# A change to a kernel

A Trainium2 kernel in raw Bass. Each change is traced through the code before it is run; then its result is given, and at the end why.

## The inputs

From the reference program:

~~~python
kernel_name = 'mk_vit_tower_cls_d2_tok_img512_r4_858d69'
~~~

The reference program's inputs, by name, type and shape:

~~~text
x: float32 [4, 3, 224, 224]
cls_tok: float32 [1, 1, 128]
L0_tok_W: float32 [128, 48]
L0_tok_b: float32 [128]
L0_tok_cls: float32 [1, 1, 128]
L0_attn_ln_g: float32 [128]
L0_attn_ln_b: float32 [128]
L0_attn_W_in: float32 [512, 128]
L0_attn_conv_w: float32 [256, 1, 4]
L0_attn_conv_b: float32 [256]
L0_attn_W_B: float32 [16, 256]
L0_attn_W_C: float32 [16, 256]
L0_attn_W_dt: float32 [256, 256]
L0_attn_b_dt: float32 [256]
L0_attn_log_A: float32 [256, 16]
L0_attn_W_out: float32 [128, 256]
L0_ffn_Wr: float32 [128, 8]
L0_ffn_W1: float32 [8, 128, 512]
L0_ffn_b1: float32 [8, 512]
L0_ffn_W2: float32 [8, 512, 128]
L0_ffn_b2: float32 [8, 128]
L1_attn_w_qkv: float32 [384, 128]
L1_attn_w_proj: float32 [128, 128]
L1_attn_b_proj: float32 [128]
L1_ffn_ln_scale: float32 [128]
L1_ffn_ln_bias: float32 [128]
L1_ffn_shared_in_w: float32 [512, 128]
L1_ffn_shared_out_w: float32 [128, 256]
L1_ffn_shared_out_b: float32 [128]
L1_ffn_expert_in_w: float32 [512, 128]
L1_ffn_expert_out_weight: float32 [8, 128, 256]
L1_ffn_expert_out_bias: float32 [8, 128]
L1_ffn_group_gate_w: float32 [2, 128]
L1_ffn_expert_gate_w: float32 [8, 128]
L1_ffn_group_bias: float32 [2]
L1_ffn_expert_bias: float32 [8]
~~~

## The kernel

This version passes the check below. Parts that the changes do not touch are left out, as marked.

~~~python
from contextlib import ExitStack
import numpy as np
import concourse.bass as bass
from concourse import mybir
from concourse.alu_op_type import AluOpType as ALU
F32 = mybir.dt.float32
BF16 = mybir.dt.bfloat16
I32 = mybir.dt.int32
U32 = mybir.dt.uint32
ACT = mybir.ActivationFunctionType
AX = mybir.AxisListType
ds = bass.ds
P = 128
BATCH = 4
D = 128
DI = 256
NS = 16
KC = 4
PV = 48
NPATCH = 3136
T = NPATCH + 2
NTOK = BATCH * T
W = 448
W0 = W + 2
# ... lines 25 to 29 left out
RPI = 3200
# ... lines 31 to 46 left out
class Chunk:
    def __init__(self, i):
        self.i, self.image, self.c = i, i // NCH, i % NCH
        self.first = self.c == 0
        self.w = W0 if self.first else W
        self.at = 0 if self.first else 2 + W * self.c
        self.slot = i % 2
        self.w_before = W0 if self.c == 1 else W
# ... lines 55 to 61 left out
        for use, bank, kind in WORK_ORDER:
# ... lines 63 to 125 left out
def phase_a(nc, ctx, mem, a, h_rows, n_rows, logits, progs):
# ... lines 127 to 141 left out
    btok, cls2, gain, bias = cols[:, 0:1], cols[:, 1:3], cols[:, 3:4], cols[:, 4:5]
# ... lines 143 to 147 left out
    zero_rows = sb("zero_rows", [RB - T, D])
    least = sb("least", [E0, NLG - NTOK])
    eps_cols = sb("eps_cols", [P, 2])
# ... lines 151 to 154 left out
    h0 = sb("h0", [P, W0])
    sq = sb("sq", [P, W0])
    l1, l12 = sb("l1", [P, W0]), sb("l12", [P, W0])
    n1 = sb("n1", [P, W0])
    u = sb("u", [P, W0])
    xn = sb("xn", [P, KC - 1 + W0])
    xm = sb("xm", [P, 2, W0])
    bcr = sb("bcr", [P, W0])
    cf = sb("cf", [P, W0])
    spx = sb("spx", [P, 2, W0])
    spe = sb("spe", [P, 2, W0])
    spl = sb("spl", [P, 2, W0])
    yt = sb("yt", [P, 2, W0])
    hn = [sb(f"hn{s}", [P, W0]) for s in range(2)]
    sz = [sb(f"sz{s}", [P, 2, W0]) for s in range(2)]
    dt = [sb(f"dt{s}", [P, 2, W0]) for s in range(2)]
    dtx = [sb(f"dtx{s}", [P, 2, W0]) for s in range(2)]
    bc = [sb(f"bc{s}", [P, W0], BF16) for s in range(2)]
    dbx = sb("dbx", [P, DBX_RING, 2, W0])
    h = sb("h", [P, NS, 2, W0])
    hc = sb("hc", [P, HC_RING, 2, W0])
    cs = sb("cs", [P, C_RING, W0])
    yz = sb("yz", [P, 2, W0])
    h1 = sb("h1", [P, W0])
    sq2 = sb("sq2", [P, W0])
    l2 = sb("l2", [P, W0])
    n2 = sb("n2", [P, W0])
    lg = sb("lg", [E0, W0])
# ... lines 183 to 188 left out
    c_rows = [nc.dram_tensor(f"c_rows{s}", [NS, W0], F32, kind="Internal").ap() for s in range(2)]
# ... lines 190 to 192 left out
    s_free = [sem(f"free{i}") for i in range(2)]
# ... lines 194 to 204 left out
    def tile_of(use, g):
        return work[nth[use, g.i][0]]
    def result(eng, use, g):
        bank, n = nth[use, g.i]
        eng.wait_ge(s_full[bank], n + 1)
        return s_free[bank]
    def taken(eng, use, g):
        bank, n = nth[use, g.i]
        eng.wait_ge(s_free[bank], n + 1)
    def sync(sp):
# ... lines 215 to 227 left out
        def store_rows(g, tile, rows, done):
            base = g.image * RB
            if g.first:
                sp.dma_start(rows[base + T:base + T + SHIFT, :], tile[0:SHIFT, 0:D]).then_inc(done, 16)
# ... lines 232 to 239 left out
        for rows in (h_rows, n_rows):
            for b in range(BATCH):
                sp.dma_start(rows[b * RB + T + SHIFT:(b + 1) * RB + SHIFT, :], zero_rows[:]).then_inc(s_end, 16)
            sp.dma_start(rows[0:SHIFT, :], zero_rows[0:SHIFT, :]).then_inc(s_end, 16)
        sp.dma_start(logits[:, NTOK:NLG], least[:]).then_inc(s_end, 16)
        for q, p, r in turns:
            if p and p.i + 1 < NTURN:
                if p.i >= 1:
                    taken(sp, "tok", chunk(p.i - 1))
# ... lines 249 to 254 left out
            if r:
                taken(sp, "trh", r)
# ... lines 257 to 260 left out
            if r:
                taken(sp, "logit", r)
                sp.dma_start(logits[:, r.image * T + r.at:r.image * T + r.at + r.w], lg[:, 0:r.w]).then_inc(s_lg_out, 16)
                taken(sp, "trn", r)
                store_rows(r, tn, n_rows, s_tn_out)
    def tensor(pe):
# ... lines 267 to 277 left out
        def add(g, n):
# ... lines 279 to 287 left out
        def turn(use, g, src):
            begin(use, g)
            o = tile_of(use, g)
# ... lines 291 to 297 left out
        for q, p, r in turns:
            for n in range(NS):
# ... lines 300 to 303 left out
                if q and n >= 2:
                    add(q, n - 2)
                if r and n < 2:
                    add(r, NS - 2 + n)
                if p:
# ... lines 309 to 313 left out
                    if n == 1:
                        taken(pe, "tok", p)
# ... lines 316 to 330 left out
                    if n == 7:
                        taken(pe, "xm1", p)
# ... lines 333 to 343 left out
                if r:
# ... lines 345 to 352 left out
                    if n == 8:
                        taken(pe, "out", r)
# ... lines 355 to 360 left out
                    if n == 12:
                        taken(pe, "cen2", r)
# ... lines 363 to 366 left out
    def scalar(act):
# ... lines 368 to 370 left out
        act.activation(neg_a[:], log_a, ACT.Exp).then_inc(s_neg_a, 1)
        act.copy(xn[:, 0:KC - 1], zeros[:]).then_inc(s_tail, 1)
        def decay(g, n):
# ... lines 374 to 376 left out
            for d in range(2):
                k = g.i * 2 * NS + 2 * n + d
                need(act, s_scan, k + 1 - DA_RING)
                act.activation(da[:, k % DA_RING, 0:g.w], dt[g.slot][:, d, 0:g.w], ACT.Exp,
                               scale=neg_a[:, d * NS + n:d * NS + n + 1]).then_inc(s_da, 1)
        for q, p, r in turns:
            for n in range(NS):
# ... lines 384 to 387 left out
                if p:
                    w = p.w
                    if n == 0:
                        need(act, s_hn, p.i)
                        if p.first:
                            act.copy(h0[:, 0:2], cls2)
                        free = result(act, "tok", p)
                        act.activation(h0[:, w - W:w], tile_of("tok", p)[:, w - W:w], ACT.Identity, bias=btok
                                       ).then_inc(free, 1)
                    if n == 1:
                        result(act, "cen", p)
                        act.activation(sq[:, 0:w], tile_of("cen", p)[:, 0:w], ACT.Square).then_inc(s_sq, 1)
                    if n == 2:
                        free = result(act, "var", p)
                        v = tile_of("var", p)[:, 0:w]
                        if p.i:
                            taken(act, "cen", chunk(p.i - 1))
                        act.activation(l1[:, 0:w], v, ACT.Ln, bias=eps_cols[:, 0:1]).then_inc(s_l1, 1)
                        act.activation(l12[:, 0:w], v, ACT.Ln, bias=eps_cols[:, 1:2]).then_inc(free, 1)
                        act.wait_ge(s_l1, p.i + 1)
                        act.activation(l1[:, 0:w], l1[:, 0:w], ACT.Exp, scale=-0.5).then_inc(s_r1, 1)
                        taken(act, "var", p)
                        act.activation(l12[:, 0:w], l12[:, 0:w], ACT.Exp, scale=-0.5).then_inc(s_r12, 1)
                    if n == 4:
                        taken(act, "cen", p)
                        act.wait_ge(s_tail, p.i + 1)
                        act.activation(xn[:, KC - 1:KC - 1 + w], u[:, 0:w], ACT.Identity, scale=gain, bias=bias
                                       ).then_inc(s_xn, 1)
                    if n == 6:
# ... lines 417 to 419 left out
                        for d in range(2):
                            free = result(act, f"xm{d}", p)
                            act.activation(xm[:, d, 0:w], tile_of(f"xm{d}", p)[:, 0:w], ACT.Silu,
                                           bias=conv_b[:, d:d + 1]).then_inc(free, 1)
                        for d in range(2):
                            free = result(act, f"z{d}", p)
                            act.activation(sz[p.slot][:, d, 0:w], tile_of(f"z{d}", p)[:, 0:w], ACT.Silu
                                           ).then_inc(free, 1)
                        act.preload_act_table_set("natural_log_exp_and_others")
                    if n == 7:
                        act.copy(xn[:, 0:KC - 1], zeros[:] if p.c == NCH - 1 else xn[:, w:w + KC - 1]).then_inc(s_tail, 1)
                        result(act, "bc", p)
                        need(act, s_c_rows, 16 * p.i)
                        act.copy(cf[32:32 + NS, 0:w], tile_of("bc", p)[32:32 + NS, 0:w]).then_inc(s_cf, 1)
                        act.copy(bc[p.slot][:, 0:w], tile_of("bc", p)[:, 0:w]).then_inc(s_bch, 1)
                    if n in (7, 8):
                        d = n - 7
                        free = result(act, f"dt{d}", p)
                        need(act, s_dt, p.i)
                        act.activation(spx[:, d, 0:w], tile_of(f"dt{d}", p)[:, 0:w], ACT.Identity,
                                       bias=dt_b[:, d:d + 1]).then_inc(free, 1)
                    if n == 8:
                        taken(act, "bc", p)
                        act.copy(bc[p.slot][64:128, 0:w], bcr[64:128, 0:w]).then_inc(s_bcm, 1)
                    if n == 9:
                        for d in range(2):
                            taken(act, f"dt{d}", p)
                        act.activation(spe[:, :, 0:w], spx[:, :, 0:w], ACT.Abs).then_inc(s_abs, 1)
                        act.wait_ge(s_abs, p.i + 1)
                        act.activation(spe[:, :, 0:w], spe[:, :, 0:w], ACT.Exp, scale=-1.0).then_inc(s_spe, 1)
                    if n == 10:
                        act.wait_ge(s_spe, p.i + 1)
                        act.activation(spl[:, :, 0:w], spe[:, :, 0:w], ACT.Ln, bias=1.0).then_inc(s_spl, 1)
                if r:
                    w = r.w
                    if n == 3:
                        free = result(act, "out", r)
                        act.copy(h1[:, 0:w], tile_of("out", r)[:, 0:w]).then_inc(free, 1)
                    if n == 8:
                        result(act, "cen2", r)
                        act.activation(sq2[:, 0:w], tile_of("cen2", r)[:, 0:w], ACT.Square).then_inc(s_sq2, 1)
                    if n == 10:
                        free = result(act, "var2", r)
                        act.activation(l2[:, 0:w], tile_of("var2", r)[:, 0:w], ACT.Ln, bias=eps_cols[:, 0:1]
                                       ).then_inc(free, 1)
                        taken(act, "var2", r)
                        act.activation(l2[:, 0:w], l2[:, 0:w], ACT.Exp, scale=-0.5).then_inc(s_r2, 1)
                    for use, at, dst, done, outs in (("trh", 11, th, s_th_out, r.outs_before),
                                                     ("logit", 13, lg, s_lg_out, r.i),
                                                     ("trn", 14, tn, s_tn_out, r.outs_before)):
                        if n == at:
                            free = result(act, use, r)
                            need(act, done, 16 * outs)
                            m, wide = (E0, w) if use == "logit" else (TT, NT * D)
                            src = tile_of(use, r)
                            if m == TT and r.cut > TT:
                                act.copy(dst[0:r.cut, 0:D], src[0:r.cut, 0:D])
                                act.copy(dst[0:m, D:wide], src[0:m, D:wide]).then_inc(free, 1)
                            else:
                                act.copy(dst[0:m, 0:wide], src[0:m, 0:wide]).then_inc(free, 1)
    def vector(dve):
# ... lines 481 to 483 left out
        dve.memset(eps_cols[:, 0:1], EPS)
        dve.memset(eps_cols[:, 1:2], EPS * EPS / (1 + EPS))
        dve.memset(zeros[:], 0.0).then_inc(s_const, 1)
        dve.wait_ge(s_weights, 16 * N_WEIGHTS)
        dve.tensor_scalar(cen_w[:], ident[:], -1.0 / D, None, ALU.add)
# ... lines 489 to 500 left out
        def scan(g, n, d):
# ... lines 502 to 508 left out
            dve.tensor_tensor_scan(h[:, n, d, 0:g.w], da[:, (g.i * 2 * NS + k) % DA_RING, 0:g.w],
                                   dbx[:, (g.i * NS + n) % DBX_RING, d, 0:g.w], state, ALU.mult, ALU.add).then_inc(s_scan, 1)
        for q, p, r in turns:
            for n in range(NS):
# ... lines 513 to 522 left out
                if p:
                    w = p.w
                    if n == 3:
                        x = tile_of("cen", p)[:, 0:w]
# ... lines 527 to 533 left out
                    if n == 8:
                        dve.wait_ge(s_bch, p.i + 1)
                        dve.tensor_tensor(bcr[64:128, 0:w], tile_of("bc", p)[64:128, 0:w], bc[p.slot][64:128, 0:w],
# ... lines 537 to 541 left out
                    if n == 10:
                        dve.wait_ge(s_spe, p.i + 1)
                        need(dve, s_spm, p.i)
                        dve.tensor_scalar(yt[:, :, 0:w], spe[:, :, 0:w], 1.0, None, ALU.add).then_inc(s_spu, 1)
                    if n == 12:
                        dve.wait_ge(s_spm, p.i + 1)
                        dve.scalar_tensor_tensor(out=dt[p.slot][:, :, 0:w], in0=spx[:, :, 0:w], scalar=0.0,
                                                 in1=spl[:, :, 0:w], op0=ALU.max, op1=ALU.add).then_inc(s_dt, 1)
                if q:
                    scan(q, n, 1)
                if p and n == 10:
                    dve.wait_ge(s_spu, p.i + 1)
                    dve.scalar_tensor_tensor(out=yt[:, :, 0:p.w], in0=yt[:, :, 0:p.w], scalar=-1.0,
                                             in1=spe[:, :, 0:p.w], op0=ALU.add, op1=ALU.subtract).then_inc(s_spd, 1)
                if r and n == 11:
                    dve.wait_ge(s_r2, r.i + 1)
                    dve.tensor_tensor(n2[:, 0:r.w], tile_of("cen2", r)[:, 0:r.w], l2[:, 0:r.w], ALU.mult
                                      ).then_inc(s_free[nth["cen2", r.i][0]], 1)
    def gpsimd(pool):
        for q, p, r in turns:
            for n in range(NS):
# ... lines 563 to 571 left out
                if p:
                    w = p.w
                    if n == 3:
                        pool.wait_ge(s_n1, p.i + 1)
                        if r:
                            result(pool, "out", r)
                        pool.tensor_tensor(hn[p.slot][:, 0:w], h0[:, 0:w], n1[:, 0:w], ALU.add).then_inc(s_hn, 1)
# ... lines 579 to 592 left out
    progs.update(after_a=after_a, a_sync=sync, a_scalar=scalar, a_vector=vector, a_gpsimd=gpsimd, a_tensor=tensor)
def phase_b(nc, ctx, mem, a, h_rows, n_rows, logits, after_a, progs):
# ... lines 595 to 622 left out
    before = sb("before", [P, P])
# ... lines 624 to 675 left out
    def vector(dve):
        after_a(dve)
        count = [0]
        def do(i):
            count[0] += 1
            i.then_inc(s_dve, 1)
            dve.wait_ge(s_dve, count[0])
# ... lines 683 to 699 left out
        do(dve.tensor_scalar(tmp[:], x[:], 0.0, 0.0, ALU.is_ge, ALU.add, accum_out=small[:, 3:4]))
# ... lines 701 to 703 left out
        do(dve.tensor_scalar(smalli[:, 0:1], small[:, 6:7], -1.0, None, ALU.add))
# ... lines 705 to 710 left out
        with dve.Fori(0, SEARCH_STEPS) as r:
# ... lines 712 to 717 left out
            for k in range(3):
                dve.tensor_scalar(counted[k][:], x[:], trial[:, k:k + 1].bitcast(F32), 0.0, ALU.is_ge, ALU.add,
# ... lines 720 to 729 left out
        do(dve.tensor_scalar(gt[:], x[:], thr, 0.0, ALU.is_gt, ALU.add, accum_out=small[:, 3:4]))
        do(dve.tensor_scalar(eq[:], x[:], thr, None, ALU.is_equal))
        do(dve.tensor_tensor_scan(rank[:], ones[:], eq[:], 0.0, ALU.mult, ALU.add))
# ... lines 733 to 736 left out
        do(dve.tensor_tensor(small[:, 9:10], p_small[:, 130:131], small[:, 8:9], ALU.add))
        do(dve.tensor_scalar(rank[:], rank[:], small[:, 9:10], float(CAP), ALU.add, ALU.is_le))
        do(dve.tensor_tensor(eq[:], eq[:], rank[:], ALU.mult))
        do(dve.tensor_tensor(gt[:], gt[:], eq[:], ALU.add))
        do(dve.tensor_copy(chosen[:], gt[:]))
        do(dve.tensor_tensor_scan(rank[:], ones[:], gt[:], 0.0, ALU.mult, ALU.add))
# ... lines 743 to 745 left out
        do(dve.tensor_scalar(place[:], rank[:], p_small[:, 131:132], None, ALU.add))
# ... lines 747 to 790 left out
    def scalar(act):
        act.wait_ge(s_dve, progs["n_negmax"])
        act.activation(tmp_a[:], x[:], ACT.Exp, bias=small[:, 1:2], accum_out=small[:, 2:3]).then_inc(s_act, 1)
        act.preload_act_table_set("gelu_and_others")
        with act.Fori(0, E0 // 2) as j:
            for s in range(2):
                e = j * 2 + s
                act.wait_ge(s_w[s], j * 64 + 64)
                for half in range(2):
                    for f in range(FT):
                        g = half * FT + f
                        act.wait_ge(s_hid_mm, e * 2 * FT + (g + 1))
                        act.activation(hid[:, f, half * 512:half * 512 + 512], p_h[f % 2][:], ACT.Gelu,
                                       bias=b1[s][:, f:f + 1]).then_inc(s_hid, 1)
                act.wait_ge(s_mine, e * 2 + 2)
                act.wait_ge(s_logit, e + 1)
                act.activation(wexp[s][:], p_l[:, 0:TILES], ACT.Exp, bias=mine[s][:, 1:2]).then_inc(s_wexp, 1)
# ... lines 808 to 861 left out
    def gpsimd(pool):
# ... lines 863 to 868 left out
        def scatter(e, s):
            need(pool, s_scatter, e * 16 * TILES)
            for i in range(TILES):
                pool.wait_ge(s_og, e * TILES + (i + 3))
                pool.indirect_dma_start(h_rows[:, :], bass.IndirectOffsetOnAxis(ap=idx[s][:, i:i + 1], axis=0),
                                        og[s][i][:], None, compute_op=ALU.add).then_inc(s_scatter, 16)
        gather(0, 0)
        for e in range(E0):
            if e + 1 < E0:
                gather(e + 1, (e + 1) % 2)
            scatter(e, e % 2)
    progs.update(b_sync=sync, b_scalar=scalar, b_vector=vector, b_gpsimd=gpsimd, b_tensor=tensor)
    return lambda eng: eng.wait_ge(s_scatter, 16 * TILES * E0)
GT = 4
GW = GT * P
NG = BATCH * RPI // GW
NH, DH = 8, 16
E1, EG = 8, 4
# ... lines 887 to 896 stand in the diff
def group_turns():
    for b in range(-4, NG):
        yield [b + k if 0 <= b + k < NG else None for k in range(5)]
def bank_table():
    nth, done = {}, {}
    for turn in group_turns():
        at = dict(zip(STAGES, turn))
        for use, bank, stage in BANK_ORDER:
            c = at[stage]
            if c is not None:
# ... lines 907 to 909 left out
def phase_c(nc, ctx, mem, a, h_rows, out, after_b, progs):
# ... lines 911 to 927 left out
    eps_cols = sb("eps_cols", [P, 2])
    picks = sb("picks", [P, E1])
    sel_e = sb("sel_e", [P, E1, P], BF16)
    earlier = sb("earlier", [P, GT, EG, EG])
    later = sb("later", [P, GT, EG, EG])
    x = [sb(f"x{s}", [P, GT, D]) for s in range(3)]
    stats, mv = sb("stats", [P, GT, 6]), sb("mv", [P, GT, 2])
    marker = sb("marker", [1, 1])
    lnv, rstd, shift = (sb(n, [P, GT]) for n in ("lnv", "rstd", "shift"))
    n3 = sb("n3", [P, GT, D])
    nt = sb("nt", [P, GW])
# ... lines 939 to 948 left out
    sq, lv, u = (sb(n, [P, GW]) for n in ("sq", "lv", "u"))
    h3 = [sb(f"h3{s}", [P, GW]) for s in range(3)]
    fl = [sb(f"fl{s}", [P, GW]) for s in range(2)]
    act_half = [sb(f"act_half{i}", [P, GW]) for i in range(2)]
    hid = [sb(f"hid{s}", [P, 4, GW]) for s in range(2)]
    cc = sb("cc", [P, GT, P])
    c_t = sb("c_t", [E1 + 1, GW])
    c_b = sb("c_b", [P, GW], BF16)
    sc = sb("sc", [P, SC_RING, 2, GW])
    res = [sb(f"res{s}", [P, GW]) for s in range(2)]
    heads = [nc.dram_tensor(f"heads{s}", [P, 8, GT * 16], F32, kind="Internal").ap() for s in range(2)]
    banks = {n: ps("p_" + n, [P, 512]) for n in ("T", "R", "M", "W0", "W1", "ACC", "CB0", "CB1")}
    route = banks["R"]
# ... lines 962 to 986 left out
    s_heads, s_dealt, s_res = ([sem(f"{n}{s}") for s in range(2)] for n in ("heads", "dealt", "res"))
    s_full = {n: sem("full_" + n) for n in banks}
    s_free = {n: sem("free_" + n) for n in banks}
    s_stats, s_mv, s_lnv, s_rstd, s_shift, s_n3 = map(sem, ("stats", "mv", "lnv", "rstd", "shift", "n3"))
# ... lines 991 to 993 left out
    s_route, s_gexp, s_c_b, s_c_r, s_c_m, s_comb, s_ex = map(
        sem, ("route", "gexp", "c_b", "c_r", "c_m", "comb", "ex"))
    LOADS = 13
    R_DIF, R_END = 8, 24
    nth = bank_table()
    turns = list(group_turns())
    def result(eng, use, c):
        bank, n = nth[use, c]
        eng.wait_ge(s_full[bank], n + 1)
        return s_free[bank]
    def taken(eng, use, c):
        bank, n = nth[use, c]
        eng.wait_ge(s_free[bank], n + 1)
# ... lines 1007 to 1012 stand in the diff
                          (earlier, "earlier"), (later, "later"), (picks, "picks_e")):
            sp.dma_start(dst[:], a[name]).then_inc(s_in, 16)
        sp.dma_start(gate_b[:], a["gate_b"].rearrange("o n -> (o n)").partition_broadcast(P)).then_inc(s_in, 16)
        for X, U, N, A, L in turns:
            if L is not None:
                if L >= 3:
# ... lines 1019 to 1024 stand in the diff
                sp.dma_start(heads[s], ot[:]).then_inc(s_heads[s], 16)
                sp.wait_ge(s_heads[s], k * 16)
# ... lines 1027 to 1035 stand in the diff
        def begin(use, c):
            bank, n = nth[use, c]
            need(pe, s_free[bank], n)
            return banks[bank]
        def end(use, c, mm):
            mm.then_inc(s_full[nth[use, c][0]], 1)
        pe.wait_ge(s_in, 16 * LOADS)
        pe.wait_ge(s_const, 2)
        for X, U, N, A, L in turns:
            def up(m):
                if U is not None:
                    if m == 0:
                        pe.wait_ge(s_fl, U + 1)
                    p = begin(f"up{m}", U)
                    end(f"up{m}", U, pe.matmul(p[:], w_up[:, m * P:(m + 1) * P], fl[U % 2][:], start=True, stop=True))
            def turn_n3():
                if A is not None:
                    p = begin("n3", A)
                    pe.wait_ge(s_n3, A + 1)
                    for j in range(GT):
                        mm = pe.transpose(p[:, j * P:(j + 1) * P], n3[:, j, :], ident[:])
                    end("n3", A, mm)
            def gates():
                if U is not None:
                    p = begin("gates", U)
                    for j in range(GT):
                        mm = pe.matmul(p[:, j * 16:j * 16 + NGATE], fl[U % 2][:, j * P:(j + 1) * P], w_gate[:],
                                       start=True, stop=True)
                    end("gates", U, mm)
            def turn_choice():
                if X is not None:
                    p = begin("trans", X)
                    pe.wait_ge(s_comb, X + 1)
                    for j in range(GT):
                        mm = pe.transpose(p[0:NC, j * P:(j + 1) * P], cc[:, j, 0:NC], ident[:])
                    end("trans", X, mm)
            def qkv_mm(j):
                if A is not None:
                    p = begin(f"qkv{j}", A)
                    taken(pe, "n3", A)
# ... lines 1076 to 1084 left out
            def shared():
                if X is not None:
                    p = begin("acc", X)
# ... lines 1088 to 1091 left out
            def spread(e):
                if X is not None:
                    p = begin(f"cb{e}", X)
                    if e == 0:
                        taken(pe, "trans", X)
                    end(f"cb{e}", X, pe.matmul(p[:], sel_e[0:NC, e, :], c_b[0:NC, :], start=True, stop=True))
            def expert(e):
                if X is not None:
                    k = X * E1 + e
                    taken(pe, f"cb{e}", X)
                    p = tile_of("acc", X)
# ... lines 1103 to 1105 left out
                    if e == E1 - 1:
                        end("acc", X, mm)
# ... lines 1108 to 1118 left out
                                       stop=(j == GT - 1), skip_group_check=True)
                    end("proj", N, mm)
            def center():
                if N is not None:
                    p = begin("cen", N)
                    end("cen", N, pe.matmul(p[:], cen_w[:], h3[N % 3][:], start=True, stop=True))
            def variance():
                if N is not None:
                    p = begin("var", N)
                    pe.wait_ge(s_sq, N + 1)
                    end("var", N, pe.matmul(p[:], mean_w[:], sq[:], start=True, stop=True))
# ... lines 1130 to 1151 stand in the diff
            spread(3)
            project()
            expert(2)
            spread(4)
            center()
            expert(3)
            spread(5)
            expert(4)
            spread(6)
            variance()
# ... lines 1162 to 1165 left out
    def scalar(act):
# ... lines 1167 to 1169 left out
        for X, U, N, A, L in turns:
            def silu(i):
                if U is not None:
                    free = result(act, f"up{2 * i}", U)
                    if i >= 2:
                        taken(act, f"up{2 * i - 3}", U)
                    act.activation(act_half[i % 2][:], tile_of(f"up{2 * i}", U)[:], ACT.Silu).then_inc(free, 1)
            def qkv_copy(j):
                if A is not None:
                    free = result(act, f"qkv{j}", A)
                    need(act, s_pv, A * GT)
                    act.copy(qkv[:, j, :], tile_of(f"qkv{j}", A)[:, 0:3 * D]).then_inc(free, 1)
            if A is not None:
# ... lines 1183 to 1188 stand in the diff
                if X:
# ... lines 1190 to 1215 stand in the diff
            if N is not None:
                free = result(act, "proj", N)
# ... lines 1218 to 1228 stand in the diff
            if L is not None:
                act.wait_ge(s_shift, L + 1)
                if L:
                    result(act, "n3", L - 1)
                for j in range(GT):
                    i = act.activation(n3[:, j, :], x[L % 3][:, j, :], ACT.Identity, scale=rstd[:, j:j + 1],
                                       bias=shift[:, j:j + 1])
                i.then_inc(s_n3, 1)
            if N is not None:
                free = result(act, "var", N)
                act.activation(lv[:], tile_of("var", N)[:], ACT.Ln, bias=eps_cols[:, 1:2]).then_inc(free, 1)
                taken(act, "var", N)
                act.activation(lv[:], lv[:], ACT.Exp, scale=-0.5).then_inc(s_r12, 1)
                taken(act, "cen", N)
                act.activation(fl[N % 2][:], u[:], ACT.Identity, scale=cols[:, 1:2], bias=cols[:, 2:3]
                               ).then_inc(s_fl, 1)
                act.preload_act_table_set("silu_and_others")
    def vector(dve):
        dve.memset(mean_w[:], 1.0 / D)
        dve.memset(eps_cols[:, 0:1], EPS)
        dve.memset(cc[:], 0.0)
        dve.memset(eps_cols[:, 1:2], EPS * EPS / (1 + EPS)).then_inc(s_const, 1)
        dve.wait_ge(s_const, 1)
        dve.memset(cc[:, :, E1:E1 + 1], 1.0)
        dve.wait_ge(s_in, 16 * LOADS)
        dve.tensor_scalar(cen_w[:], ident[:], -1.0 / D, None, ALU.add)
        dve.tensor_copy(sel_e[:], picks[:].unsqueeze(2).to_broadcast([P, E1, P])).then_inc(s_const, 1)
        wide = [P, GT, EG]
# ... lines 1257 to 1268 stand in the diff
                    for j in range(GT):
                        i = dve.bn_stats(stats[:, j, :], x[L % 3][:, j, :])
                    i.then_inc(s_stats, 1)
                    dve.wait_ge(s_stats, L + 1)
                    dve.memset(marker[:], 0.0)
                    for j in range(GT):
                        i = dve.bn_aggr(mv[:, j, :], stats[:, j, :])
                    i.then_inc(s_mv, 1)
            def less_mean():
                if L is not None:
                    dve.wait_ge(s_rstd, L + 1)
                    dve.wait_ge(s_mv, L + 1)
                    need(dve, s_n3, L)
                    dve.scalar_tensor_tensor(out=shift[:], in0=mv[:, :, 0], scalar=-1.0, in1=rstd[:], op0=ALU.mult,
                                             op1=ALU.mult).then_inc(s_shift, 1)
            def hidden(i):
                if U is not None:
                    taken(dve, f"up{2 * i}", U)
                    free = result(dve, f"up{2 * i + 1}", U)
                    dve.tensor_tensor(hid[U % 2][:, i, :], act_half[i % 2][:], tile_of(f"up{2 * i + 1}", U)[:], ALU.mult
                                      ).then_inc(free, 1)
            def split_mid():
                if X is not None:
                    dve.wait_ge(s_c_b, 2 * X + 2)
                    p = tile_of("trans", X)
                    dve.tensor_tensor(p[64:NC, :], p[64:NC, :], c_b[64:NC, :], ALU.subtract).then_inc(s_c_r, 1)
            def split_low():
                if X is not None:
                    dve.wait_ge(s_c_m, X + 1)
                    dve.tensor_tensor(c_b[96:NC, :], tile_of("trans", X)[96:NC, :], c_b[96:NC, :], ALU.subtract
                                      ).then_inc(s_free["M"], 1)
            def scale(e):
                if X is not None:
                    k = X * E1 + e
                    free = result(dve, f"cb{e}", X)
                    if k >= SC_RING:
                        old = k - SC_RING
                        if old % E1 == E1 - 1:
                            result(dve, "acc", old // E1)
                        else:
                            dve.wait_ge(s_ex, old // E1 * (E1 - 1) + old % E1 + 1)
# ... lines 1310 to 1321 stand in the diff
                    dve.tensor_reduce(score[:, j * NH:(j + 1) * NH, :],
                                      prod[j][:].rearrange("p (h g d) -> p h g d", h=NH, g=NH), AX.X, ALU.add
                                      ).then_inc(s_score, 1)
            def less_top():
                if A is not None:
                    dve.wait_ge(s_score, A * GT + GT)
                    dve.tensor_reduce(top[:], score[:], AX.X, ALU.max).then_inc(s_top, 1)
                    dve.wait_ge(s_top, A + 1)
                    dve.tensor_tensor(score[:], score[:], top[:].unsqueeze(2).to_broadcast(heads2), ALU.subtract
                                      ).then_inc(s_dif, 1)
            def probs():
                less_mean()
                if A is not None:
                    dve.wait_ge(s_exp, A + 1)
                    dve.tensor_reduce(denom[:], expo[:], AX.X, ALU.add).then_inc(s_den, 1)
# ... lines 1337 to 1341 left out
            def sum_values(c, j):
                if c is not None:
                    dve.wait_ge(s_pv, c * GT + (j + 1))
                    if c:
                        result(dve, "o", c - 1)
                    dve.tensor_reduce(o[:, j, :], prod[j][:].rearrange("p (h g) -> p h g", g=NH), AX.X, ALU.add
                                      ).then_inc(s_o, 1)
            def rescale():
                if N is not None:
                    dve.wait_ge(s_r12, N + 1)
# ... lines 1352 to 1357 stand in the diff
                dve.tensor_tensor(gate[:], raw[:, :, 0:NGATE], gate_b[:].unsqueeze(1).to_broadcast([P, GT, NGATE]),
                                  ALU.add).then_inc(free, 1)
                taken(dve, "gates", U)
                do(dve.tensor_tensor(in1, gate[:, :, 1:2], gate0, ALU.is_gt))
                do(dve.tensor_scalar(in0, in1, -1.0, 1.0, ALU.mult, ALU.add))
                do(dve.tensor_tensor(ea, gate[:, :, 2:2 + EG], in0.to_broadcast(wide), ALU.mult))
                do(dve.tensor_tensor(eb[:], gate[:, :, 2 + EG:2 + 2 * EG], in1.to_broadcast(wide), ALU.mult))
                do(dve.tensor_tensor(eown[:], ea, eb[:], ALU.add))
# ... lines 1366 to 1372 stand in the diff
                do(dve.tensor_tensor(ep[:], eexp[:], by_sum, ALU.mult))
                do(dve.tensor_tensor(ep_p, eexp[:], by_sum, ALU.mult))
                other = ep[:].unsqueeze(2).to_broadcast(square)
                own = ep_p.unsqueeze(3).to_broadcast(square)
                do(dve.tensor_tensor(ge, other, own, ALU.is_ge))
                do(dve.tensor_tensor(gtt, other, own, ALU.is_gt))
                do(dve.tensor_tensor(ge, ge, earlier[:], ALU.mult))
                do(dve.tensor_tensor(gts[:], gtt, later[:], ALU.mult))
                do(dve.tensor_tensor(ge, ge, gts[:], ALU.add))
                do(dve.tensor_reduce(rank, ge, AX.X, ALU.add))
                do(dve.tensor_scalar(sel[:], rank, 2.0, None, ALU.is_lt))
                do(dve.tensor_tensor(etop[:], ep_p, sel[:], ALU.mult))
                do(dve.tensor_reduce(tsum, etop[:], AX.X, ALU.add))
# ... lines 1386 to 1430 stand in the diff
                taken(pool, f"qkv{j}", A)
                need(pool, s_o, A * GT + (j + 1 - GT))
                q, k = qkv[:, j, 0:D], qkv[:, j, D:2 * D]
                pool.tensor_tensor(prod[j][:].rearrange("p (h g d) -> p h g d", h=NH, g=NH),
                                   q.rearrange("p (h d) -> p h d", d=DH).unsqueeze(2).to_broadcast([P, NH, NH, DH]),
                                   k.rearrange("p (g d) -> p g d", d=DH).unsqueeze(1).to_broadcast([P, NH, NH, DH]),
                                   ALU.mult).then_inc(s_qk, 1)
            for j in range(GT) if A is not None else ():
                pool.wait_ge(s_prob, A + 1)
                v = qkv[:, j, 2 * D:3 * D]
# ... lines 1441 to 1444 left out
    progs.update(c_sync=sync, c_scalar=scalar, c_vector=vector, c_gpsimd=gpsimd, c_tensor=tensor)
def lay_out(i):
# ... lines 1447 to 1451 left out
    wbc = halves(np.concatenate([wb, z, wc, z, wb, z, wb, z], 0).T)
    cols = np.concatenate([
        f["L0_tok_b"][:, None], f["cls_tok"].reshape(D, 1), f["L0_tok_cls"].reshape(D, 1),
        f["L0_attn_ln_g"][:, None], f["L0_attn_ln_b"][:, None], f["L0_attn_conv_b"].reshape(2, P).T,
        f["L0_attn_b_dt"].reshape(2, P).T, halves(f["L0_attn_log_A"]).reshape(P, 2 * NS)], 1)
# ... lines 1457 to 1459 left out
    m = {"patches": x, "wtok": f["L0_tok_W"].T, "cols": cols, "w_in": f["L0_attn_W_in"].T,
         "ident": np.eye(P, dtype=np.float32), "picks": picks, "w_bc": wbc, "w_dt": halves(f["L0_attn_W_dt"].T),
         "taps": f["L0_attn_conv_w"].reshape(DI, KC).T,
         "w_out": halves(f["L0_attn_W_out"].T), "w_r": f["L0_ffn_Wr"]}
    part, col = np.arange(P)[:, None], np.arange(SPAN)[None, :]
    token = np.minimum(part % 16 * SPAN + col, NTOK - 1)
    image, t = token // T, token % T
    m["rows"] = (image * RB + np.where(t < SHIFT, t + T, t)).astype(np.int32)
# ... lines 1468 to 1478 left out
    m["w_qkv"] = f["L1_attn_w_qkv"].T
    m["w_proj"] = f["L1_attn_w_proj"].T
    pairs = lambda v: v.reshape(2, 2, P, D).transpose(1, 0, 2, 3).reshape(4 * P, D)
    m["w_up"] = np.concatenate([pairs(f["L1_ffn_shared_in_w"]), pairs(f["L1_ffn_expert_in_w"])], 0).T
    m["w_so"] = halves(f["L1_ffn_shared_out_w"].T)
    m["w_ex"] = halves(f["L1_ffn_expert_out_weight"].transpose(2, 0, 1).reshape(HF, E1 * D))
    m["w_gate"] = np.concatenate([f["L1_ffn_group_gate_w"], f["L1_ffn_expert_gate_w"]], 0).T
# ... lines 1486 to 1495 left out
def kernel(**inputs):
# ... lines 1497 to 1505 left out
    got = r.results[0]["rolled"].T.reshape(BATCH, RPI, D)[:, :T]
    return np.concatenate([got[:, T - SHIFT:], got[:, :T - SHIFT]], 1)
~~~

## The check

Each version is built for the chip and then run in the instruction-level simulator with its race detector on. The run must end, and the outputs must be finite and agree with the reference within bounds. A version can fail by a data race, a semaphore race, a deadlock, NaN or inf, wrong values, a read of memory that it has not written, or a refusal by the build. The simulator fills memory that was never written with NaN and refuses most reads of bytes that still belong to an earlier tile.

## Change 1, to the kernel above

~~~diff
--- before.py
+++ after.py
@@ -887,10 +887,10 @@
 HF = 256
 NGATE = 2 + E1
 NC = 104
-BANK_ORDER = (("n3", "T", "A"), ("up0", "W0", "U"), ("up1", "W1", "U"), ("trans", "M", "X"), ("qkv0", "T", "A"),
-              ("gates", "R", "U"), ("up2", "W0", "U"), ("up3", "W1", "U"), ("qkv1", "T", "A"), ("o", "T", "N"),
-              ("acc", "ACC", "X"), ("qkv2", "T", "A"), ("up4", "W0", "U"), ("up5", "W1", "U"), ("qkv3", "T", "A"),
-              ("cb0", "CB0", "X"), ("cb1", "CB1", "X"), ("up6", "W0", "U"), ("up7", "W1", "U"), ("cb2", "CB0", "X"),
+BANK_ORDER = (("n3", "T", "A"), ("up0", "W0", "U"), ("up1", "W1", "U"), ("qkv0", "T", "A"), ("gates", "R", "U"),
+              ("up2", "W0", "U"), ("up3", "W1", "U"), ("qkv1", "T", "A"), ("trans", "M", "X"), ("o", "T", "N"),
+              ("up4", "W0", "U"), ("up5", "W1", "U"), ("acc", "ACC", "X"), ("qkv2", "T", "A"), ("up6", "W0", "U"),
+              ("up7", "W1", "U"), ("qkv3", "T", "A"), ("cb0", "CB0", "X"), ("cb1", "CB1", "X"), ("cb2", "CB0", "X"),
               ("cb3", "CB1", "X"), ("proj", "M", "N"), ("cb4", "CB0", "X"), ("cen", "M", "N"), ("cb5", "CB1", "X"),
               ("cb6", "CB0", "X"), ("var", "T", "N"), ("cb7", "CB1", "X"))
 STAGES = ("X", "U", "N", "A", "L")
@@ -1007,6 +1007,9 @@
     def tile_of(use, c):
         return banks[nth[use, c][0]]
     def sync(sp):
+        def store(c):
+            taken(sp, "acc", c)
+            sp.dma_start(out[:, c * GW:(c + 1) * GW], res[c % 2][:]).then_inc(s_res[c % 2], 16)
         after_b(sp)
         for dst, name in ((ident, "ident"), (w_qkv, "w_qkv"), (w_proj, "w_proj"), (w_up, "w_up"), (w_gate, "w_gate"),
                           (bias9, "bias9"), (cols, "cols_c"), (w_so, "w_so"), (w_ex, "w_ex"),
@@ -1019,6 +1022,8 @@
                     result(sp, "proj", L - 3)
                 sp.dma_start(x[L % 3][:], h_rows[L * GW + SHIFT:(L + 1) * GW + SHIFT, :].rearrange(
                     "(j p) d -> p j d", p=P)).then_inc(s_x[L % 3], 16)
+            if X:
+                store(X - 1)
             if N is not None:
                 s, k = N % 2, N // 2 + 1
                 taken(sp, "o", N)
@@ -1027,9 +1032,7 @@
                 for j in range(8):
                     sp.dma_start(dealt[s][j * DH:(j + 1) * DH, :, :],
                                  heads[s][:, j, :].rearrange("(h d) c -> d h c", d=DH)).then_inc(s_dealt[s], 16)
-            if X is not None:
-                taken(sp, "acc", X)
-                sp.dma_start(out[:, X * GW:(X + 1) * GW], res[X % 2][:]).then_inc(s_res[X % 2], 16)
+        store(NG - 1)
         for s in range(2):
             sp.wait_ge(s_res[s], 16 * ((NG + 1 - s) // 2))
     def tensor(pe):
@@ -1130,22 +1133,22 @@
             turn_n3()
             up(0)
             up(1)
-            turn_choice()
             qkv_mm(0)
             gates()
             up(2)
             up(3)
             qkv_mm(1)
+            turn_choice()
             turn_o()
+            up(4)
+            up(5)
             shared()
             qkv_mm(2)
-            up(4)
-            up(5)
+            up(6)
+            up(7)
             qkv_mm(3)
             spread(0)
             spread(1)
-            up(6)
-            up(7)
             expert(0)
             spread(2)
             expert(1)
@@ -1183,6 +1186,9 @@
                 free = result(act, "n3", A)
                 act.copy(nt[:], tile_of("n3", A)[:]).then_inc(free, 1)
             silu(0)
+            qkv_copy(0)
+            silu(1)
+            qkv_copy(1)
             if X is not None:
                 p = tile_of("trans", X)
                 result(act, "trans", X)
@@ -1190,26 +1196,28 @@
                     result(act, "cb7", X - 1)
                 act.copy(c_b[0:NC, :], p[0:NC, :]).then_inc(s_c_b, 1)
                 act.copy(c_t[:], p[0:E1 + 1, :]).then_inc(s_c_b, 1)
-            qkv_copy(0)
-            if X is not None:
-                act.wait_ge(s_c_r, X + 1)
-                act.copy(c_b[64:NC, :], tile_of("trans", X)[64:NC, :]).then_inc(s_c_m, 1)
-            silu(1)
-            qkv_copy(1)
             if N is not None:
                 free = result(act, "o", N)
                 if N:
                     act.wait_ge(s_heads[1 - N % 2], ((N - 1) // 2 + 1) * 16)
                 act.copy(ot[:].rearrange("p j c -> p c j"), tile_of("o", N)[:].rearrange("p (c j) -> p c j", j=8)
                          ).then_inc(free, 1)
+            silu(2)
+            if X is not None:
+                act.wait_ge(s_c_r, X + 1)
+                act.copy(c_b[64:NC, :], tile_of("trans", X)[64:NC, :]).then_inc(s_c_m, 1)
             qkv_copy(2)
-            silu(2)
+            silu(3)
             qkv_copy(3)
-            silu(3)
             if U is not None:
                 act.preload_act_table_set("natural_log_exp_and_others")
                 act.wait_ge(s_route, U * R_END + R_DIF)
                 act.activation(eexp[:], esel, ACT.Exp).then_inc(s_gexp, 1)
+            if L is not None:
+                act.wait_ge(s_mv, L + 1)
+                act.activation(lnv[:], mv[:, :, 1], ACT.Ln, bias=eps_cols[:, 0:1]).then_inc(s_lnv, 1)
+                act.wait_ge(s_lnv, L + 1)
+                act.activation(rstd[:], lnv[:], ACT.Exp, scale=-0.5).then_inc(s_rstd, 1)
             if A is not None:
                 act.wait_ge(s_dif, A + 1)
                 act.activation(expo[:], score[:], ACT.Exp, scale=DH ** -0.5).then_inc(s_exp, 1)
@@ -1218,11 +1226,6 @@
                 if N >= 3:
                     taken(act, "acc", N - 3)
                 act.activation(h3[N % 3][:], tile_of("proj", N)[:], ACT.Identity, bias=cols[:, 0:1]).then_inc(free, 1)
-            if L is not None:
-                act.wait_ge(s_mv, L + 1)
-                act.activation(lnv[:], mv[:, :, 1], ACT.Ln, bias=eps_cols[:, 0:1]).then_inc(s_lnv, 1)
-                act.wait_ge(s_lnv, L + 1)
-                act.activation(rstd[:], lnv[:], ACT.Exp, scale=-0.5).then_inc(s_rstd, 1)
             if N is not None:
                 result(act, "cen", N)
                 act.activation(sq[:], tile_of("cen", N)[:], ACT.Square).then_inc(s_sq, 1)
@@ -1257,12 +1260,17 @@
         square = [P, GT, EG, EG]
         three = [P, GT, 3, EG]
         heads2 = [P, GT * NH, NH]
+        routed = [0]
+        def do(i):
+            routed[0] += 1
+            i.then_inc(s_route, 1)
+            dve.wait_ge(s_route, routed[0])
+        def finish(c):
+            free = result(dve, "acc", c)
+            if c >= 2:
+                dve.wait_ge(s_res[c % 2], (c // 2) * 16)
+            dve.tensor_tensor(res[c % 2][:], tile_of("acc", c)[:], h3[c % 3][:], ALU.add).then_inc(free, 1)
         for X, U, N, A, L in turns:
-            steps = [0]
-            def do(i):
-                steps[0] += 1
-                i.then_inc(s_route, 1)
-                dve.wait_ge(s_route, U * R_END + steps[0])
             def stats_of():
                 if L is not None:
                     dve.wait_ge(s_x[L % 3], (L // 3 + 1) * 16)
@@ -1310,12 +1318,6 @@
                     dve.tensor_tensor(sc[:, k % SC_RING, :, :], hid[X % 2][:, 2:4, :],
                                       tile_of(f"cb{e}", X)[:].unsqueeze(1).to_broadcast([P, 2, GW]), ALU.mult
                                       ).then_inc(free, 1)
-            def finish():
-                if X is not None:
-                    free = result(dve, "acc", X)
-                    if X >= 2:
-                        dve.wait_ge(s_res[X % 2], (X // 2) * 16)
-                    dve.tensor_tensor(res[X % 2][:], tile_of("acc", X)[:], h3[X % 3][:], ALU.add).then_inc(free, 1)
             def sum_scores(j):
                 if A is not None:
                     dve.wait_ge(s_qk, A * GT + (j + 1))
@@ -1352,6 +1354,8 @@
                     dve.scalar_tensor_tensor(out=u[:], in0=tile_of("cen", N)[:], scalar=(1 + EPS) ** -0.5, in1=lv[:],
                                              op0=ALU.mult, op1=ALU.mult).then_inc(s_free["M"], 1)
             def choose_group():
+                if X is not None:
+                    dve.wait_ge(s_comb, X + 1)
                 free = result(dve, "gates", U)
                 raw = tile_of("gates", U)[:, 0:GT * 16].rearrange("p (j k) -> p j k", k=16)
                 do(dve.tensor_tensor(gate0, raw[:, :, 0:1], gate_b[:, 0:1].unsqueeze(1).to_broadcast([P, GT, 1]), ALU.add))
@@ -1366,7 +1370,7 @@
                 do(dve.tensor_reduce(gmax, eown[:], AX.X, ALU.max))
                 do(dve.tensor_tensor(esel, eown[:], gmax.unsqueeze(2).to_broadcast(wide), ALU.subtract))
             def choose_experts():
-                dve.wait_ge(s_gexp, U + 1)
+                dve.wait_ge(s_gexp, X + 1)
                 do(dve.tensor_reduce(gsum, eexp[:], AX.X, ALU.add))
                 do(dve.reciprocal(ginv, gsum))
                 by_sum = ginv.unsqueeze(2).to_broadcast(wide)
@@ -1386,45 +1390,47 @@
                 do(dve.tensor_scalar(tsum, tsum, 1e-8, None, ALU.add))
                 do(dve.reciprocal(tinv, tsum))
                 do(dve.tensor_tensor(share[:], etop[:], tinv.unsqueeze(2).to_broadcast(wide), ALU.mult))
-                if U:
-                    result(dve, "trans", U - 1)
+                if X:
+                    result(dve, "trans", X - 1)
                 for g, inside in enumerate((in0, in1)):
                     dve.tensor_tensor(cc[:, :, g * EG:(g + 1) * EG], sel[:], inside.to_broadcast(wide), ALU.mult)
                     copies = cc[:, :, 32:P].rearrange("p j (r k) -> p j r k", k=32)[:, :, :, g * EG:(g + 1) * EG]
                     i = dve.tensor_tensor(
                         copies, share[:].unsqueeze(2).to_broadcast(three), inside.unsqueeze(3).to_broadcast(three), ALU.mult)
                 i.then_inc(s_comb, 1)
+            sum_values(N, 2)
             sum_values(N, 3)
+            if X:
+                finish(X - 1)
             hidden(0)
-            split_mid()
+            if X is not None:
+                choose_experts()
             hidden(1)
             if U is not None:
                 choose_group()
+            split_mid()
+            hidden(2)
             split_low()
-            hidden(2)
             sum_scores(0)
             hidden(3)
             sum_scores(1)
             scale(0)
             scale(1)
             sum_scores(2)
-            stats_of()
             scale(2)
             sum_scores(3)
             less_top()
             scale(3)
+            stats_of()
+            scale(4)
             probs()
-            scale(4)
             scale(5)
             scale(6)
             rescale()
             scale(7)
-            if U is not None:
-                choose_experts()
             sum_values(A, 0)
             sum_values(A, 1)
-            finish()
-            sum_values(A, 2)
+        finish(NG - 1)
     def gpsimd(pool):
         for X, U, N, A, L in turns:
             for j in range(GT) if A is not None else ():
~~~

### Trace

1. Hunks in the order of the diff.
   - `BANK_ORDER`: new positions for `trans`, `up4`..`up7`, `acc`, `qkv3`, numbering uses of M, W0, W1, ACC and T.
   - `sync`: a `store(c)` helper. Output stores move to the next turn (`if X: store(X - 1)`), plus `store(NG - 1)`. Touches `res`, `s_res`, ACC's free count.
   - `tensor`: `turn_choice()` moves from before `qkv_mm(0)`/`gates()` to after `qkv_mm(1)`; `up(4..7)` move up.
   - `scalar`: `qkv_copy`, `silu`, the `c_b` copies and the `lnv`/`rstd` pair are reordered.
   - `vector`: `do` counts cumulatively; `finish(c)` is late by a turn; `choose_experts` runs for X at the head of the next turn; `choose_group` waits on `s_comb`; `split_mid`, `stats_of` and `sum_values(…, 2)` move.

2. Turns. NG = 4·3200/512 = 25. Turn b carries X=b, U=b+1, N=b+2, A=b+3, L=b+4, from b=-4 to 24. The group that is U in one turn is X in the next.

3. Bank numbering. PE issues on T: n3, qkv0, qkv1, o, qkv2, qkv3, var; the table gives the same. On M: trans, proj, cen, the same. W0 takes up0, 2, 4, 6 and W1 takes 1, 3, 5, 7. CB0 and CB1 alternate unchanged. Counts agree.

4. `s_route`. `choose_group` has eight `do` calls: gate0, in1, in0, ea, eb, eown, gmax, esel. `choose_experts` has sixteen: gsum, ginv, ep, ep_p, ge, gtt, ge, gts, ge, rank, sel, etop, tsum, tsum, tinv, share. Turn -1 (U=0) reaches 8 and ACT waits for 0·24+8. Turn 0 goes 8→24→32 and ACT waits for 1·24+8=32. Turn 23 (U=24) ends at 584 = 24·24+8. Turn 24 has only `choose_experts`, reaching 600. Does ACT overwrite `eexp` too early? Its wait for 32 lies beyond the 16 steps that read the old `eexp`, so no. `choose_experts` waits `s_gexp` ≥ X+1, raised in the previous turn.

5. Late `finish` and `store`. Turn 0 does nothing, turn 1 finishes 0, turn 24 finishes 23, and the tail does 24. Even slot: 13 stores; odd: 12, matching `(NG + 1 - s) // 2`. `h3[(X-1)%3]` is also `h3[N%3]` since N=X+2. ACT holds its write with `taken(act, "acc", N - 3)`, and N-3=X-1 is freed by that very `finish`. `acc` for X begins on PE only after that free. Closed.

6. Could the engines wait in a ring? In a middle turn DVE does `finish`, `hidden(0)` (needs up1 and silu0), then `choose_experts`. PE reaches `turn_choice` after qkv1, needing `s_comb` ≥ X+1, which DVE supplies without needing `trans` of X. ACT has done silu0 and silu1 before waiting on `trans`. `hidden(1)` needs up2/up3, both ahead of `turn_choice`; `split_mid` needs `c_b`, copied once `trans` ends. `silu(2)` precedes ACT's wait on `s_c_r`, and up4 needs only silu1. DVE's `split_low` gets `s_c_m`, then `hidden(2)`. `stats_of` precedes `scale(4)`, and ACT's `s_mv` wait precedes `expo` and `h3`, of which `h3` feeds `center`; DVE needs neither of those before `stats_of`. No ring appears.

7. `act_half[0]` in `silu(0)` against `hidden(2)` of the previous group: up0 follows up7 on PE, and up7 needs up5's release by `hidden(2)`. `act_half[1]`: up1 needs up7's release by `hidden(3)`, and `silu(1)` needs up2, issued after up1. Both close. `sum_values(N, 2)` keeps its `s_pv` count N·4+3, in the order 0, 1, 2, 3. `cc` is rewritten after `result(dve, "trans", X - 1)`.

8. Bank R. Which operands of routing lie in it? `route = banks["R"]` names the bank; the lines that form the views are left out. The printed operands are split: `gate[:]`, `eb[:]`, `eown[:]`, `gts[:]`, `sel[:]` are tensors, while `gate0`, `in0`, `in1`, `ea`, `esel`, `ge`, `gtt`, `ep_p`, `rank` and `tsum` are ready-made views. No binary step takes two distinct bare views. The pair `ep`/`ep_p` is computed twice, and `gts[:]` exists beside `gtt`, as would be needed to keep one PSUM input per instruction; the Trainium skill's PSUM page states that limit for VectorE. So the views are taken to be columns of R beyond the 64 that `gates` fills. All eight banks are named, so there is no spare one.

9. What keeps PE's next `gates` off R while `choose_experts` works there? `begin("gates", U)` needs `s_free["R"]` ≥ U. That count is raised by the `gate` addition inside the previous `choose_group`, far ahead of `choose_experts`. In the earlier order, PE ran `turn_choice()` first, with `pe.wait_ge(s_comb, X + 1)`, and only then `gates()`. `s_comb` is raised by the last `cc` write, so that wait covered every use of R.

10. The new order, turn b=0 (X=0, U=1). PE: n3, up0, up1, qkv0, `gates` for U=1, writing R columns 0..57; then up2, up3, qkv1, and only then the `s_comb` ≥ 1 wait. DVE: `hidden(0)` waits for up1, then runs sixteen chained steps on R views plus the `cc` writes reading `in0`/`in1`. PE's waits before `gates` are: T free from the previous turn, `s_n3` ≥ 4 and `s_fl` ≥ 2 (previous turn's ACT), W0/W1 free from the previous turn, n3 copied by ACT, and `s_free["R"]` ≥ 1. Does any imply `choose_experts` of 0 has finished? None does; all can be met before its first step. `hidden(0)` depends on up1, so DVE enters the block just about when PE does qkv0 and `gates`.

11. The new `dve.wait_ge(s_comb, X + 1)` in `choose_group` orders DVE with itself only. Disjoint columns do not help: the Trainium skill's PSUM page says a TensorE write and a VectorE read or write in the same bank and quadrant at once raise a collision, whichever bytes they touch. Both cover the same partitions. Turns 0 to 23 all repeat this.

12. Weighing. Counts, bank numbering, the late `finish` and the wait graph hold. The fault is the lost order between `gates(U)` on PE and `choose_experts` of X on DVE in bank R, first possible in turn 0, with timing that makes overlap likely. The doubt left is the unseen view definitions and whether disjoint columns are reported. The forecast is a PSUM bank conflict.

Verdict before the run: it fails with a data race (chance of passing: 13 in 100).

### Result

The version failed with a data race.

~~~text
PsumBankConflict: PSUM bank conflict (core 0): DVE WRITE(c_p_R) and the earlier PE WRITE(c_p_R) both use PSUM bank 1, partitions 0-31, and nothing orders them: the earlier instruction is PE instruction #2882 and engine DVE is only synchronized with PE instructions through #2877.
Prior Instruction I-23100 :  PE Matmult out=[dt.float32@c_p_R_set+48:[[512, 128], [1, 10]]] in=[dt.float32@c_w_gate_set:[[10, 128], [1, 10]], dt.float32@c_fl1_set+384:[[512, 128], [1, 128]]] start_tensor_calc=True stop_tensor_calc=True tile_size=(128, 128) tile_position=(0, 0)  update:S[c_full_R]++1
Current Instruction I-7275 : DVE TensorReduce wait:S[c_gexp]>=1 out=[dt.float32@c_p_R_set+128:[[512, 128], [1, 4]]] in=[dt.float32@c_eexp_set:[[16, 128], [4, 4], [1, 4]]] op=AluOpType.add axis=AxisListType.X  update:S[c_route]++1
~~~

## Trying a fix

Steps 9 and 10 found it: the prior `Matmult` at `c_p_R_set+48` is `gates` of U=1, j=3, reading `fl1`; the current `TensorReduce` at `+128`, waiting `c_gexp` >= 1, is `gsum` of X=0. `gates` must again follow PE's `s_comb` wait, which `turn_choice` already holds.

~~~diff
--- before.py
+++ after.py
@@ -1135,9 +1135,9 @@
             up(1)
             qkv_mm(0)
-            gates()
             up(2)
             up(3)
             qkv_mm(1)
             turn_choice()
+            gates()
             turn_o()
             up(4)
~~~

PE now passes `s_comb` >= X+1 before `gates` of U, so all of `choose_experts` of X is ordered before the write to R. In `BANK_ORDER` R has only `gates`, so no bank count changes. DVE needs just `up0` to `up3` before `choose_group`, all issued earlier, so no new ring appears. The remaining risk is a second fault hidden behind the first in the moved ACT and DVE work, or in lines left out. Chance of passing: 86 in 100.

The patched version passed the check.

The run confirms that the moved call of `gates()` closes the conflict on R and that no fault was hidden behind it; the patched version was not run on a chip. The patch cures the fault. It gives up the early place of `gates`, before `up2`, `up3`, `qkv1` and `trans`. Another place to mend is inside `gates`: a wait on `s_comb`, only where X is not None. `BANK_ORDER` may stay, since R has one use.

## Why change 1 failed

The deciding rule is on the PSUM page of the Trainium skill: a TensorE write and a VectorE access to one bank and quadrant at once collide, even at disjoint columns. Before the change, the `s_comb` wait in `turn_choice()` stood ahead of `gates()` and ordered all routing work on R first. A chip would be harmed whenever the two overlap in time (not run).

The trace in hindsight. The forecast was right, and by the true cause. Steps 9 and 10 decided it. One sentence of step 6 is false: it puts `split_low` before `hidden(2)`, but change 1 makes the DVE order `split_mid()`, `hidden(2)`, `split_low()`. The absence of a ring still holds, because `hidden(2)` needs only up4, up5 and `silu(2)`, and `silu(2)` precedes ACT's wait on `s_c_r`; the patched version ran to its end with that order. Step 8 rested on left-out view definitions ("taken to be columns of R beyond the 64"); the message confirms this for `gsum`. The same sentence is wrong that `gates` fills 64 columns: it writes 10 of every 16, up to column 57. The doubt in step 12 over "whether disjoint columns are reported" is settled too: they are.

To carry over. When a matmul or a block of vector work moves across a semaphore wait, list every other engine's use of that PSUM bank in the same quadrants, scratch columns included, and check that waits still order the matmul before or after each of them; the bank's own free count may be released earlier.
